# A change to a kernel

A Trainium2 kernel in raw Bass. Each change is traced through the code before it is run; then its result is given, and at the end why.

## The inputs

From the reference program:

~~~python
kernel_name = 'mk_prb_d1_jaxref_r2_11a9bf'
_drawn_inputs = setup_inputs
def setup_inputs(seed: int=0):
    np.random.seed(seed)
    _w = jnp.asarray
    def _L0_attn_setup():
        import jax, jax.numpy as jnp
        import numpy as np
        B, S, E = (2, 1024, 512)
        H, W_SIZE = (16, 128)
        D = E // H
        key = jax.random.key(seed)
        ks = jax.random.split(key, 7)
        std = 1.0 / np.sqrt(E)
        return {'x': jax.random.normal(ks[0], (B, S, E), dtype=jnp.float32), 'Wq': jax.random.normal(ks[1], (E, E), dtype=jnp.float32) * std, 'bq': jax.random.normal(ks[2], (E,), dtype=jnp.float32) * std, 'Wk': jax.random.normal(ks[3], (E, E), dtype=jnp.float32) * std, 'bk': jax.random.normal(ks[4], (E,), dtype=jnp.float32) * std, 'Wv': jax.random.normal(ks[5], (E, E), dtype=jnp.float32) * std, 'bv': jax.random.normal(ks[6], (E,), dtype=jnp.float32) * std}
    _L0_attn_in = _L0_attn_setup()
    def _L0_ffn_setup():
        import math
        import jax, jax.numpy as jnp
        import numpy as np
        CAPACITY_FACTOR = 1.25
        key = jax.random.key(seed)
        ks = jax.random.split(key, 5)
        B, S, H, F, E = (4, 2048, 512, 512, 32)
        scale_in = 1.0 / math.sqrt(H)
        scale_mid = 1.0 / math.sqrt(F)
        return {'x': jax.random.normal(ks[0], (B, S, H), dtype=jnp.float32), 'w_router': jax.random.normal(ks[1], (H, E), dtype=jnp.float32) * scale_in, 'w_gate': jax.random.normal(ks[2], (E, H, F), dtype=jnp.float32) * scale_in, 'w_up': jax.random.normal(ks[3], (E, H, F), dtype=jnp.float32) * scale_in, 'w_down': jax.random.normal(ks[4], (E, F, H), dtype=jnp.float32) * scale_mid}
    _L0_ffn_in = _L0_ffn_setup()
    _d = {'L0_attn_x': _L0_attn_in['x'], 'L0_attn_Wq': _L0_attn_in['Wq'], 'L0_attn_bq': _L0_attn_in['bq'], 'L0_attn_Wk': _L0_attn_in['Wk'], 'L0_attn_bk': _L0_attn_in['bk'], 'L0_attn_Wv': _L0_attn_in['Wv'], 'L0_attn_bv': _L0_attn_in['bv'], 'L0_ffn_w_router': _L0_ffn_in['w_router'], 'L0_ffn_w_gate': _L0_ffn_in['w_gate'], 'L0_ffn_w_up': _L0_ffn_in['w_up'], 'L0_ffn_w_down': _L0_ffn_in['w_down']}
    _x0 = _d['L0_attn_x']
    _d['L0_attn_x'] = jax.random.normal(jax.random.fold_in(jax.random.key(seed), 1), (8, 1024, 512), dtype=_x0.dtype)
    del _x0
    return _d
def setup_inputs(seed=0):
    import zlib
    import numpy as np
    out = dict(_drawn_inputs(seed))
    spreads = {}
    factors = {'L0_attn_Wq': 2.833, 'L0_attn_bq': 8.0, 'L0_attn_bk': 8.0, 'L0_attn_bv': 8.0}
    for name, (base, spread) in spreads.items():
        noise = np.random.default_rng([zlib.crc32(name.encode()), seed]).standard_normal(out[name].shape)
        drawn = base * np.exp(spread * noise) if base else spread * noise
        out[name] = jnp.asarray(drawn.astype(out[name].dtype))
    for name, factor in factors.items():
        out[name] = (out[name] * factor).astype(out[name].dtype)
    return out
~~~

## The kernel

This version passes the check below. Parts that the changes do not touch are left out, as marked.

~~~python
from contextlib import ExitStack
import numpy as np
import concourse.bass as bass
from concourse import mybir
ALU = mybir.AluOpType
ACT = mybir.ActivationFunctionType
F32 = mybir.dt.float32
F32R = mybir.dt.float32r
BF16 = mybir.dt.bfloat16
U32 = mybir.dt.uint32
I32 = mybir.dt.int32
P = 128
class Once:
    def __init__(self, engine):
        self.engine = engine
        self.passed = {}
    def wait_ge(self, sem, value):
        if value > self.passed.get(id(sem), 0):
            self.passed[id(sem)] = value
            self.engine.wait_ge(sem, value)
def build(nc, x, Wq, bq, Wk, bk, Wv, bv, w_router, w_gate, w_up, w_down, out):
    B, S, E = x.shape
    H = 16
    D = E // H
    CH = E // D
# ... lines 26 to 28 left out
    NX, _, FF = w_gate.shape
    CAP = -(-5 * TOK // (4 * NX))
    SLOTS = NX * CAP
    KT = E // P
    QH = 4
    QT = QH * HT
    NQ = TOK // QT
# ... lines 36 to 39 left out
    TPQ = QT // P
# ... lines 41 to 49 left out
    SCALE = float(D) ** -0.5
# ... lines 51 to 70 left out
    for b_ in range(B):
        for t_ in range(NT):
            after = (6, 7, 8, 9, 10, 11, 14, 15)[t_] if b_ < B - 1 else 6 + t_
            late_add_at[(b_ * QB + QB - 1) * NT + after] = b_ * NT + t_
# ... lines 75 to 77 left out
    with ExitStack() as ctx:
        def sem(name):
            return ctx.enter_context(nc.semaphore(name))
        def sb(name, shape, dt=F32, c=None):
# ... lines 82 to 87 left out
        p_proj = ps("p_proj", [P, 2, 512])
        p_misc = ps("p_misc", [P, 512])
        token_of = sb("token_of", [P, NR, NX], U32)
        gate_of = sb("gate_of", [P, NR, NX])
        ident = sb("ident", [P, P])
# ... lines 93 to 95 left out
        def sb1(name, shape, dt=F32):
# ... lines 97 to 107 left out
        xt = sb1("xt", [P, 2, KT, QT], F32R)
        xn = sb1("xn", [P, TPQ, E])
# ... lines 110 to 175 left out
        s_xturn, s_xhi, s_xlo = sem("s_xturn"), sem("s_xhi"), sem("s_xlo")
        s_proj, s_pout, s_phi, s_plo = sem("s_proj"), sem("s_pout"), sem("s_phi"), sem("s_plo")
        s_projv, s_vadd, s_vst = sem("s_projv"), sem("s_vadd"), sem("s_vst")
        s_q = [sem(f"s_q{i}") for i in range(3)]
        s_k = [[sem(f"s_k{i}{j}") for j in range(3)] for i in range(2)]
# ... lines 181 to 183 left out
        s_expl, s_place, s_scatter = sem("s_expl"), sem("s_place"), sem("s_scatter")
# ... lines 185 to 189 left out
        s_far, s_fare, s_dsum, s_den, s_fin, s_add, s_norm = (sem(n) for n in (
            "s_far", "s_fare", "s_dsum", "s_den", "s_fin", "s_add", "s_norm"))
# ... lines 192 to 197 left out
        s_ehi, s_eloD, s_eloP = sem("s_ehi"), sem("s_elo_dve"), sem("s_elo_pool")
        s_xg = [sem(f"s_xg{i}") for i in range(2)]
        s_yb = [sem(f"s_yb{i}") for i in range(2)]
        s_ys = [sem(f"s_ys{i}") for i in range(2)]
        s_xeT, s_xehi, s_xelo = sem("s_xe_turn"), sem("s_xe_hi"), sem("s_xe_lo")
        s_gate, s_up, s_silu, s_hid = sem("s_gate"), sem("s_up"), sem("s_silu"), sem("s_hid")
        s_hhi, s_hlo, s_down, s_y = sem("s_hhi"), sem("s_hlo"), sem("s_down"), sem("s_y")
        ROUTE = 18
        NEWTON = 14
# ... lines 207 to 212 stand in the diff
        def wide(v):
            return v.unsqueeze(2).broadcast_to([P, 4 * QH, D])
        def cols(v):
# ... lines 216 to 221 stand in the diff
            def turn_weights(i):
                w.wait_ge(s_const, N_CONST)
                w.wait_ge(s_wraw[i], 32)
                src = raw_qkv[i].rearrange("p (t e) -> p t e", t=KT)
                for k in range(KT):
                    if i:
                        w.wait_ge(s_whi, KT * (i - 1) + k + 1)
                        w.wait_ge(s_wlo, KT * (i - 1) + k + 1)
                    for f in range(KT):
                        m = e.transpose(turn_banks[k][:, f * P:(f + 1) * P], src[:, f, k * P:(k + 1) * P], ident[:])
                    m.then_inc(s_wturn, 1)
# ... lines 233 to 243 stand in the diff
                w.wait_ge(s_wlo, KT * (which + 1))
                w.wait_ge(s_xhi, TPQ * (q + 1))
# ... lines 246 to 265 stand in the diff
                w.wait_ge(s_xlo, TPQ * (q + 1))
                if q >= 2:
                    w.wait_ge(s_add, 2 * (q - 2) + 1)
                for i in range(2 * KT):
                    k, a = divmod(i, 2)
                    m = e.matmul(p_misc[0:2 * NX, 0:QT], wr_parts[:, k].rearrange("p a n -> p (a n)"), xt[:, a, k, :],
                                 start=i == 0, stop=i == 2 * KT - 1)
                m.then_inc(s_logit, 1)
            def route_turn(q):
                w.wait_ge(s_logT, q + 1)
                if q >= 2:
                    w.wait_ge(s_fare, 2 * (q - 2) + 2)
                for t in range(TPQ):
                    m = e.transpose(p_misc[:, t * 2 * NX:(t + 1) * 2 * NX], logitT[:, t * P:(t + 1) * P],
                                    ident[0:2 * NX, 0:2 * NX])
                m.then_inc(s_logturn, 1)
            def place(q):
                new = q % 2
                w.wait_ge(s_route, ROUTE * q + R_HOT + TPQ - 1)
                if q:
                    w.wait_ge(s_frow, q)
                for t in range(TPQ):
                    terms = ([(ones_bf, seen[:, 1 - new, :])] if q else []) + \
                        [(ones_bf, onehot[:, u, :]) for u in range(t)] + [(tri, onehot[:, t, :])]
                    for i, (a, b) in enumerate(terms):
                        m = e.matmul(p_misc[:, t * NX:(t + 1) * NX], a[:], b, start=i == 0, stop=i == len(terms) - 1)
                m.then_inc(s_place, 1)
            def far_sums(q):
                w.wait_ge(s_v[q % 2], 16 * QH * (q // 2 + 1))
                w.wait_ge(s_route, ROUTE * min(q + 1, NQ - 1) + R_LOGIT)
                w.wait_ge(s_add, 2 * q)
                for t in range(NT):
                    for g in range(QH):
                        cols_g = slice(g * D, (g + 1) * D)
                        m = e.matmul(p_misc[cols_g, 2 * t:2 * t + 2], vn[:, q % 2, t, cols_g], ones2[:],
                                     start=True, stop=True, skip_group_check=True)
                m.then_inc(s_vsum, 1)
            def far_sums_turn(q):
                w.wait_ge(s_vsplit, 2 * q + 2)
                e.transpose(p_misc[0:2 * NT, 0:P], vsum[:].rearrange("p a t -> p (a t)").bitcast(F32),
                            ident[:]).then_inc(s_vturn, 1)
            def scores(s, g):
                q, T = divmod(s, NT)
                first, nj = window(T)
                n = s * QH + g
                row = g * HT
# ... lines 312 to 318 stand in the diff
                e.matmul(p_score[:, g % 2, 0:CH * nj * TT],
                         qn[:, row + T * TT:row + (T + 1) * TT, :].rearrange("p t c -> p (t c)"),
                         ks[q % 2][:, :, row + first * TT:row + (first + nj) * TT],
                         start=True, stop=True).then_inc(s_score, 1)
            def turn_probs(s, jj):
                if s >= NS or (s, jj) not in turn_no:
                    return
                n = turn_no[s, jj]
                w.wait_ge(s_exp, 2 * s + 2)
# ... lines 328 to 330 left out
                for g in range(QH):
                    m = e.transpose(p_turn[:, n % 2, g * P:(g + 1) * P],
                                    prob[:, (s * QH + g) % SR, jj * P:(jj + 1) * P], ident[:])
# ... lines 334 to 339 left out
            def weigh(s):
# ... lines 341 to 348 left out
                for jj in range(nj):
                    for g in range(QH):
                        m = e.matmul(p_att[g * D:(g + 1) * D, col:col + P],
                                     vn[:, q % 2, first + jj, g * D:(g + 1) * D],
# ... lines 353 to 355 left out
            def far_part(s):
# ... lines 357 to 362 left out
                else:
                    w.wait_ge(s_logT, min(q + 2, NQ - 1) + 1)
                    w.wait_ge(s_add, 2 * q + 1)
# ... lines 366 to 368 left out
                for t in range(4):
                    m = e.matmul(p_misc[:, t * P:(t + 1) * P],
                                 far_pick_r[:, t0 + t:t0 + t + 1].broadcast_to([2 * NT, P]), far_rows[:, q % 2, :],
                                 start=True, stop=True)
                m.then_inc(s_far, 1)
            def finish(s):
                q, T = divmod(s, NT)
                h = s // 4
                w.wait_ge(s_att, h + 1)
                w.wait_ge(s_fare, h + 1)
                if T >= 4:
                    w.wait_ge(s_route, ROUTE * min(q + 2, NQ - 1) + R_LOGIT)
# ... lines 381 to 407 stand in the diff
                    route_turn(q + 1)
                if T == 3 and q < NQ:
                    far_sums_turn(q)
                if T == 4 and ahead:
                    place(q + 1)
                turn_probs(s, 0)
                if more:
# ... lines 415 to 420 stand in the diff
                if T == 1 and q > 0 or T == 5:
                    finish(s - 2)
# ... lines 423 to 428 stand in the diff
                rows = tab_rows.rearrange("n (c two) -> n c two", two=2)
                for r in range(NR):
                    for v in range(2):
                        m = e.transpose(p_misc[0:wide_of[r], (2 * r + v) * NX:(2 * r + v + 1) * NX],
                                        rows[:, r * P:r * P + wide_of[r], v], ident[0:NX, 0:NX])
                m.then_inc(s_tabturn, 1)
            def turn_xe(x_, r):
                wd = wide_of[r]
                n = NR * x_ + r
                w.wait_ge(s_xg[x_ % 2], 16 * NR * (x_ // 2 + 1))
                if n:
                    w.wait_ge(s_add, 2 * NQ)
                    w.wait_ge(s_xehi, n)
                    w.wait_ge(s_xelo, n)
                for k in range(KT):
                    m = e.transpose(p_misc[:, k * wd:(k + 1) * wd], xg[0:wd, x_ % 2, r, k * P:(k + 1) * P],
                                    ident[0:wd, 0:wd])
# ... lines 446 to 471 left out
            ybank = [p_proj[:, 0, :], p_proj[:, 1, :], p_att[:]]
            def down(x_):
                i = 3 * x_ + 2
                for r in range(NR):
# ... lines 476 to 480 left out
                    elif n == 2:
                        w.wait_ge(s_att, 2 * NQ)
                    else:
                        w.wait_ge(s_vadd, TPQ * NQ)
                    for j in range(3 * KT):
                        f, (a, b) = j // 3, TERMS[j % 3]
                        w.wait_ge(s_hhi, x_ * KT + f + 1)
                        w.wait_ge(s_hlo, x_ * KT + f + 1)
                        m = e.matmul(ybank[n % 3][0:wd, :], hparts[:, a, f, r * P:r * P + wd],
                                     wsplit[:, i % RS, b, f, :], start=j == 0, stop=j == 3 * KT - 1)
                    m.then_inc(s_down, 1)
# ... lines 492 to 505 stand in the diff
            route_turn(0)
# ... lines 507 to 512 stand in the diff
            step(NS - 2)
            step(NS - 1)
            turn_xe(0, 0)
            step(NS)
            step(NS + 1)
            turn_xe(0, 1)
            turn_xe(0, 2)
            for x_ in range(NX):
# ... lines 521 to 525 left out
        def act_program(engine):
            w = Once(engine)
            e = engine
            def weights_hi(i):
                for k in range(KT):
                    w.wait_ge(s_wturn, KT * i + k + 1)
                    e.activation(wt[:, i, 0, k, :], turn_banks[k], ACT.Copy).then_inc(s_whi, 1)
            def x_hi(tt):
                q, j = divmod(tt, TPQ)
                w.wait_ge(s_xturn, tt + 1)
# ... lines 536 to 542 stand in the diff
                w.wait_ge(s_newton, NEWTON * (q + 1))
                if q:
                    w.wait_ge(s_xturn, tt - TPQ + 1)
                    w.wait_ge(s_xnst[j], 16 * q)
                    w.wait_ge(s_resadd, tt - TPQ + 1)
                e.activation(xn[:, j, :], res[:, tt % XR, :], ACT.Identity, bias=shift[:, j:j + 1],
                             scale=rstd[:, j:j + 1]).then_inc(s_xn, 1)
            def stage_out(q, which, f):
                half = f // 2
                w.wait_ge(s_proj, 2 * KT * q + KT * which + f + 1)
                w.wait_ge(s_wraw[which], 32)
                if which:
                    w.wait_ge(s_q[half], 128 * (q + 1))
                elif q:
                    w.wait_ge(s_k[(q - 1) % 2][half], 128 * ((q - 1) // 2 + 1))
                e.activation(stage[:, 1, f, :], p_proj[:, f % 2, 0:QT], ACT.Identity,
                             bias=bias[:, which, f:f + 1]).then_inc(s_pout, 1)
            def logits_out(q):
                w.wait_ge(s_logit, q + 1)
                e.activation(logitT[:], p_misc[0:2 * NX, 0:QT], ACT.Copy).then_inc(s_logT, 1)
            def router_exp(q):
                w.wait_ge(s_route, ROUTE * q + R_NTOP)
                if q:
                    w.wait_ge(s_route, ROUTE * (q - 1) + R_GATE)
                for t in range(TPQ):
                    a = e.activation(expl[:, t], logit[:, t, :], ACT.Exp, bias=ntop[:, t:t + 1],
                                     accum_out=expsum[:, t:t + 1])
                a.then_inc(s_expl, 1)
            def far_rows_out(q):
                w.wait_ge(s_vturn, q + 1)
                e.activation(far_rows[:, q % 2, :], p_misc[0:2 * NT, 0:P], ACT.Copy).then_inc(s_frow, 1)
            def exps(s, pair):
# ... lines 575 to 577 left out
                two = slice(2 * pair, 2 * pair + 2)
# ... lines 579 to 595 left out
                if n >= PR:
                    w.wait_ge(s_pv, turn_list[n - PR][0] + 1)
                e.activation(probT[:, n % PR, :], p_turn[:, n % 2, :], ACT.Copy).then_inc(s_turned[0], 1)
            def att_out(s):
                w.wait_ge(s_pv, s + 1)
                w.wait_ge(s_fin, s // 4)
                e.activation(attT[:], p_att[:], ACT.Copy).then_inc(s_att, 1)
            def step(s):
                q, T = divmod(s, NT)
# ... lines 605 to 628 stand in the diff
                if T in (5, 6) and q + 2 < NQ:
                    layer_norm((q + 2) * TPQ + T - 5)
            def attention_done():
                w.wait_ge(s_score, NS * QH)
                w.wait_ge(s_masked, NS * QH)
                w.wait_ge(s_plo, 2 * KT * NQ)
                w.wait_ge(s_turn, len(turn_list))
                w.wait_ge(s_turned[1], turned_count[NS - 1, 1])
                w.wait_ge(s_projv, TPQ * NQ)
# ... lines 638 to 661 left out
            def xe_hi(x_, r):
# ... lines 663 to 666 left out
                e.activation(xe[:, x_ % 2, 0, :, r * P:r * P + wd],
                             p_misc[:, 0:KT * wd].rearrange("p (k t) -> p k t", k=KT), ACT.Copy).then_inc(s_xehi, 1)
# ... lines 669 to 679 left out
            weights_hi(0)
            for tt in range(TPQ):
                x_hi(tt)
            for f in range(KT):
                stage_out(0, 0, f)
            weights_hi(1)
            for f in range(KT):
                stage_out(0, 1, f)
            weights_hi(2)
            for tt in range(TPQ, 2 * TPQ):
                layer_norm(tt)
            logits_out(0)
            for tt in range(TPQ, 2 * TPQ):
                x_hi(tt)
            router_exp(0)
            exps(0, 0)
            exps(0, 1)
            for s in range(NS):
                step(s)
            attention_done()
            split_hi(0)
            xe_hi(0, 0)
            step(NS)
            split_hi(1)
            step(NS + 1)
            xe_hi(0, 1)
            split_hi(2)
# ... lines 707 to 717 left out
        def dve_program(engine):
# ... lines 719 to 739 left out
                    w.wait_ge(s_whi, KT * i + k + 1)
                    e.tensor_tensor(wt[:, i, 1, k, :], turn_banks[k], wt[:, i, 0, k, :].bitcast(F32),
                                    ALU.subtract).then_inc(s_wlo, 1)
            def split_router():
                w.wait_ge(s_wr, 16)
                e.tensor_copy(wr_parts[:, :, 0, :], wr[:]).then_inc(s_rsplit, 1)
                w.wait_ge(s_rsplit, 1)
                e.tensor_tensor(wr_parts[:, :, 1, :], wr[:], wr_parts[:, :, 0, :].bitcast(F32),
                                ALU.subtract).then_inc(s_rsplit, 1)
# ... lines 749 to 755 stand in the diff
                w.wait_ge(s_bv, 16)
                w.wait_ge(s_vst, 16 * q)
                e.tensor_tensor(stage_v[:, t, :], p_proj[:, t, :], bias_v[:], ALU.add).then_inc(s_vadd, 1)
            def logits(q):
                both = p_misc[:, 0:TPQ * 2 * NX].rearrange("p (t a n) -> p t a n", t=TPQ, a=2)
                w.wait_ge(s_logturn, q + 1)
                e.tensor_copy(logit_lo[:], both[:, :, 1, :]).then_inc(s_route, 1)
                w.wait_ge(s_route, ROUTE * q + R_LO)
                w.wait_ge(s_expl, q)
# ... lines 765 to 783 left out
            def place(q):
                base, new = ROUTE * q, q % 2
                tiles = slice(q * TPQ, (q + 1) * TPQ)
                w.wait_ge(s_route, base + R_HOT + TPQ - 1)
                if q:
                    e.tensor_tensor(seen[:, new, :], seen[:, 1 - new, :], onehot[:, 0, :],
                                    ALU.add).then_inc(s_route, 1)
                else:
                    e.tensor_copy(seen[:, new, :], onehot[:, 0, :]).then_inc(s_route, 1)
                w.wait_ge(s_route, base + R_SEEN)
                e.tensor_tensor(seen[:, new, :], seen[:, new, :], onehot[:, 1, :], ALU.add).then_inc(s_route, 1)
                w.wait_ge(s_place, q + 1)
                for t in range(TPQ):
                    e.tensor_tensor_reduce(pos_junk[:, t], onehot[:, t, :], p_misc[:, t * NX:(t + 1) * NX], 1.0, 0.0,
                                           ALU.mult, ALU.add, pos[:, t:t + 1]).then_inc(s_route, 1)
                w.wait_ge(s_route, base + R_POS + TPQ - 1)
                e.tensor_scalar(rej[:], pos[:], float(CAP), FAR, ALU.is_gt, ALU.mult).then_inc(s_route, 1)
                e.scalar_tensor_tensor(out=slot_f[:], in0=top_f[:], scalar=float(CAP), in1=pos[:], op0=ALU.mult,
                                       op1=ALU.add).then_inc(s_route, 1)
                w.wait_ge(s_route, base + R_SLOTF)
                e.scalar_tensor_tensor(out=slot_of[:, tiles], in0=slot_f[:], scalar=-1.0, in1=rej[:], op0=ALU.add,
                                       op1=ALU.add).then_inc(s_route, 1)
                w.wait_ge(s_expl, q + 1)
                e.reciprocal(id_gate[:, tiles, 1], expsum[:]).then_inc(s_route, 1)
            def far_split(q):
                src = p_misc[:, 0:2 * NT].rearrange("p (t two) -> p t two", two=2)[:, :, 0]
# ... lines 810 to 838 left out
            def far_weigh(s):
                q, T = divmod(s, NT)
                h, par, t0 = s // 4, q % 2, (T // 4) * 4
                four = slice(t0, t0 + 4)
# ... lines 843 to 846 left out
                e.tensor_tensor(cols(far_e[:]), cols(p_misc[:]), wide(eo), ALU.mult).then_inc(s_fare, 1)
            def far_add(s):
                h = s // 4
                w.wait_ge(s_fin, h + 1)
                w.wait_ge(s_fare, h + 1)
                e.tensor_tensor(far_e[:], p_misc[:], far_e[:], ALU.add).then_inc(s_add, 1)
                q, T = divmod(s, NT)
                par, t0 = q % 2, (T // 4) * 4
                four = slice(t0, t0 + 4)
                w.wait_ge(s_dsum, 2 * h + 2)
                w.wait_ge(s_norm, 4 * h)
                e.reciprocal(tg(rden[:, par, four, :]), tg(den[:, par, four, :])).then_inc(s_den, 1)
# ... lines 859 to 875 stand in the diff
                    place(q + 1)
                if more:
                    masked(s + 1, 2)
                    masked(s + 1, 3)
                if T == 7 and q + 2 < NQ:
                    x_lo((q + 2) * TPQ + 1)
                if q + 2 < NQ:
                    if T == 3:
# ... lines 884 to 892 left out
            def table_out():
                w.wait_ge(s_tabturn, 1)
                for r in range(NR):
                    wd = wide_of[r]
                    e.tensor_copy(token_of[0:wd, r, :], p_misc[0:wd, 2 * r * NX:(2 * r + 1) * NX])
                    d = e.tensor_copy(gate_of[0:wd, r, :], p_misc[0:wd, (2 * r + 1) * NX:(2 * r + 2) * NX])
                d.then_inc(s_token, 1)
            def attention_done():
# ... lines 901 to 903 left out
                w.wait_ge(s_projv, TPQ * NQ)
# ... lines 905 to 922 left out
            def xe_lo(x_, r):
# ... lines 924 to 926 left out
                e.tensor_tensor(xe[:, x_ % 2, 1, :, r * P:r * P + wd],
                                p_misc[:, 0:KT * wd].rearrange("p (k t) -> p k t", k=KT), hi.bitcast(F32),
# ... lines 929 to 939 left out
            ybank = [p_proj[:, 0, :], p_proj[:, 1, :], p_att[:]]
# ... lines 941 to 954 left out
            weights_lo(0)
            for tt in range(TPQ):
                x_lo(tt)
            weights_lo(1)
            weights_lo(2)
            split_router()
            for tt in range(TPQ, 2 * TPQ):
                norm_stats(tt)
            norm_scale(1)
            for t in range(TPQ):
                v_add(0, t)
            for tt in range(TPQ, 2 * TPQ):
                x_lo(tt)
            logits(0)
            choose(0)
            place(0)
            for pair in range(2):
                masked(0, 2 * pair)
                masked(0, 2 * pair + 1)
            for s in range(NS - 2):
                step(s)
            table_out()
            step(NS - 2)
            w.wait_ge(s_projv, TPQ * NQ)
            e.memset(xg[:], 0.0).then_inc(s_clear, 1)
            step(NS - 1)
            attention_done()
# ... lines 982 to 1000 left out
        def pool_program(engine):
# ... lines 1002 to 1008 left out
            made(e.memset(ident[:], 0.0))
            made(e.memset(mask[:], 1.0))
            w.wait_ge(s_const, done)
            made(e.affine_select(out=ident[:], in_=ident[:], compare_op=ALU.not_equal, fill=1.0, base=0,
# ... lines 1013 to 1059 left out
            def residual(tt):
                w.wait_ge(s_xn, tt + 1)
                e.tensor_tensor(res[:, tt % XR, :], res[:, tt % XR, :], xn[:, tt % TPQ, :],
# ... lines 1063 to 1069 left out
                        in_=id_gate[:, tt, :], in_offset=None, bounds_check=SLOTS - 1,
                        oob_is_err=False).then_inc(s_scatter, 16)
            def stage_split(q, which, f):
                n = 2 * KT * q + KT * which + f
                hi, lo = stage[:, 0, f, :], stage[:, 1, f, :]
                w.wait_ge(s_pout, n + 1)
                e.tensor_copy(hi.bitcast(F32R), lo).then_inc(s_phi, 1)
                w.wait_ge(s_phi, n + 1)
                e.tensor_tensor(lo.bitcast(F32R), lo, hi, ALU.subtract).then_inc(s_plo, 1)
# ... lines 1079 to 1085 stand in the diff
                src = q_land[:].bitcast(F32).rearrange("p c (g t) -> p g t c", g=QH)
                dst = qn[:].rearrange("p (g t) c -> p g t c", g=QH)
                e.tensor_copy(dst[:, :, cut, :], src[:, :, cut, :]).then_inc(s_copy, 1)
            def denominators(s):
                q, T = divmod(s, NT)
                h, par, t0 = s // 4, q % 2, (T // 4) * 4
                four = slice(t0, t0 + 4)
                eo = tg(e_out[:, par, four, :])
                total = tg(den[:, par, four, :])
# ... lines 1095 to 1099 left out
            def normalize(s):
# ... lines 1101 to 1103 left out
                w.wait_ge(s_add, h + 1)
# ... lines 1105 to 1112 left out
                for_t = ao[:, t0:t0 + 4, qd * P:(qd + 1) * P].rearrange("p t (g d) -> p t g d", d=D)
                tiles = far_e[:].rearrange("p (t g d) -> p t g d", t=4, g=QH)
                rd = rden[:, par, t0:t0 + 4, :]
                for t in range(4):
                    e.tensor_tensor(for_t[:, t], tiles[:, t], rd[:, t].unsqueeze(2).broadcast_to([P, QH, D]),
                                    ALU.mult).then_inc(s_norm, 1)
            def late_add(s):
                if s not in late_add_at:
                    return
                tt = late_add_at[s]
                r, t = tt % LR, tt % NT
                w.wait_ge(s_late[r], 16 * (tt // LR + 1))
                w.wait_ge(s_norm, 8 * (tt // NT) * QB + 8 * (QB - 1) + (4 if t < 4 else 8))
                e.tensor_tensor(ao[:, t, :], ao[:, t, :], late[:, r, :], ALU.add).then_inc(s_resdone, 1)
# ... lines 1127 to 1137 stand in the diff
                    scatter_slots(q + 1)
                if q + 2 < NQ:
                    if T == 4:
                        newton_steps(q + 2)
                    if T == 7:
                        residual((q + 2) * TPQ)
                if T == 0 and 0 < q < NQ - 1:
                    residual((q + 1) * TPQ + 1)
                if T == 1 and 0 < q <= NQ or T == 5 and q < NQ:
# ... lines 1147 to 1190 left out
            for which in range(2):
                for f in range(KT):
                    stage_split(0, which, f)
# ... lines 1194 to 1221 left out
        def sp_program(engine):
# ... lines 1223 to 1229 left out
            def norm_out(tt):
# ... lines 1231 to 1234 left out
                e.dma_start(xn_rows[tt * P:(tt + 1) * P, :], xn[:, j, :]).then_inc(s_xnst[j], 16)
            def move(q, which, half):
                dst, landed, hi_row, lo_row, _ = landing(q, which)
                w.wait_ge(s_plo, 2 * KT * q + KT * which + 2 * half + 2)
                if which == 0:
                    w.wait_ge(s_copy, 4 * q)
                elif q >= 2:
                    w.wait_ge(s_score, (q - 1) * NT * QH)
                for part, row in ((0, hi_row), (1, lo_row)):
                    for c4 in range(4):
                        e.dma_start(
# ... lines 1246 to 1258 stand in the diff
                            stage_v[:]).then_inc(s_vst, 16)
            def fetch_v(q):
                w.wait_ge(s_vst, 16 * (q + 1))
                if q >= 2:
                    w.wait_ge(s_pv, (q - 1) * NT)
                    w.wait_ge(s_vsum, q - 1)
                heads = v_rows[q * QT:(q + 1) * QT, :].rearrange("(g t) (c d) -> g (t c) d", g=QH, d=D)
                for g in range(QH):
                    e.dma_start(vn[:, q % 2, :, g * D:(g + 1) * D],
                                heads[g].rearrange("(n p) d -> p n d", p=P)).then_inc(s_v[q % 2], 16)
# ... lines 1269 to 1275 left out
                e.dma_start(late[:, r, :], sum_rows[tt * P:(tt + 1) * P, :]).then_inc(s_late[r], 16)
            def late_store(s):
                if s not in late_add_at:
                    return
                tt = late_add_at[s]
                t = tt % NT
                w.wait_ge(s_resdone, tt + 1)
                e.dma_start(out_rows[tt * P:(tt + 1) * P, :], ao[:, t, :]).then_inc(s_store[t], 16)
            def step(s):
# ... lines 1285 to 1303 stand in the diff
                    norm_out((q + 1) * TPQ + 1)
                if T == 0 and 0 < q < NQ - 2:
                    for tt in range((q + 2) * TPQ, (q + 3) * TPQ):
                        load_x(tt)
                late_store(s - 1)
                late_load(s)
            def load_w(i):
                x_, which = divmod(i, 3)
                if i >= RW:
# ... lines 1313 to 1325 left out
                e.dma_start(bias[:, i, :], bm.rearrange("(t p) -> p t", p=P),
                            allow_slow_non_contiguous=True).then_inc(s_wraw[i], 16)
            e.dma_start(bias_v[:], bv.unsqueeze(0).broadcast_to([P, E])).then_inc(s_bv, 16)
            e.dma_start(wr[:], w_router.rearrange("(k p) n -> p k n", p=P)).then_inc(s_wr, 16)
            w.wait_ge(s_const, N_CONST)
            e.dma_start(slot_table.rearrange("(p n) two -> p (n two)", p=P),
                        prob[:, 0, 0:2 * SLOTS // P]).then_inc(s_tab, 16)
            for tt in range(TPQ):
                norm_out(tt)
# ... lines 1335 to 1344 stand in the diff
            for tt in range(TPQ, 2 * TPQ):
                norm_out(tt)
                load_x(tt + TPQ)
            for s in range(NS - 1):
                step(s)
                if s == NS - NT:
                    w.wait_ge(s_scatter, 16 * NTOK)
                    w.wait_ge(s_copy, 4 * NQ)
                    e.dma_start(tab_rows, slot_table.rearrange("(n c) two -> n (c two)", n=NX)).then_inc(s_tabin, 16)
            w.wait_ge(s_projv, TPQ * NQ)
# ... lines 1355 to 1398 left out
    shape = inputs["L0_attn_x"].shape
# ... lines 1400 to 1403 left out
~~~

## The check

Each version is built for the chip and then run in the instruction-level simulator with its race detector on. The run must end, and the outputs must be finite and agree with the reference within bounds. A version can fail by a data race, a semaphore race, a deadlock, NaN or inf, wrong values, a read of memory that it has not written, or a refusal by the build. The simulator fills memory that was never written with NaN and refuses most reads of bytes that still belong to an earlier tile.

## Change 1, to the kernel above

~~~diff
--- before.py
+++ after.py
@@ -207,6 +207,8 @@
         R_LO, R_LOGIT, R_MAX, R_NTOP, R_IDX, R_TOPF, R_HOT, R_SEEN, R_POS, R_REJ, R_SLOTF, R_SLOT, R_GATE = (
             1, 2, 3, 5, 6, 8, 9, 11, 13, 15, 16, 17, 18)
         N_CONST = 25
+        def x_bank(tt):
+            return p_misc[:] if tt >= 2 * TPQ and tt % TPQ else p_proj[:, tt % TPQ, :]
         turn_banks = [p_turn[:, 0, :], p_turn[:, 1, :], p_score[:, 0, :], p_score[:, 1, :]]
         def landing(q, which):
             return (q_land, s_q, 0, 1, 2) if which == 0 else (ks[q % 2], s_k[q % 2], 0, 2, 1)
@@ -216,6 +218,10 @@
             return v.rearrange("p (n d) -> p n d", d=D)
         def tg(v):
             return v.rearrange("p t g -> p (t g)")
+        SPLITS = ((0,), (1, 2), (3,), (4, 5), (6, 7), (), (), ())
+        FIRST = (0, 1)
+        BETWEEN = ((2,), (3, 4), (7, 8), (9, 10), (13, 14, 15), (), (), ())
+        AFTER = ((), (5, 6), (), (11, 12), (), (), (), ())
         def pe_program(engine):
             w = Once(engine)
             e = engine
@@ -233,11 +239,14 @@
             def turn_x(tt):
                 q, j = divmod(tt, TPQ)
                 w.wait_ge(s_xn, tt + 1)
-                w.wait_ge(s_vadd, TPQ * (q - 1) + j + 1)
+                if q < 2 or j == 0:
+                    w.wait_ge(s_vadd, TPQ * (q - 1) + j + 1)
+                else:
+                    w.wait_ge(s_add, 2 * (q - 2) + 1)
                 for k in range(KT):
-                    m = e.transpose(p_proj[:, j, k * P:(k + 1) * P], xn[:, j, k * P:(k + 1) * P], ident[:])
+                    m = e.transpose(x_bank(tt)[:, k * P:(k + 1) * P], xn[:, j, k * P:(k + 1) * P], ident[:])
                 m.then_inc(s_xturn, 1)
-            def project(q, which, f):
+            def project(q, which, f, half):
                 r = f % 2
                 n = 2 * KT * q + KT * which + f
                 w.wait_ge(s_whi, KT * (which + 1))
@@ -246,20 +255,24 @@
                 w.wait_ge(s_xlo, TPQ * (q + 1))
                 if n % (2 * KT) >= 2:
                     w.wait_ge(s_pout, n - 1)
-                for i in range(3 * KT):
+                else:
+                    w.wait_ge(s_vadd, TPQ * q)
+                for i in range(6 * half, 6 * half + 6):
                     k, (a, b) = i // 3, TERMS[i % 3]
                     m = e.matmul(p_proj[:, r, 0:QT], wt[:, which, a, k, f * P:(f + 1) * P], xt[:, b, k, :],
                                  start=i == 0, stop=i == 3 * KT - 1)
-                m.then_inc(s_proj, 1)
-            def project_v(q, t):
+                if half:
+                    m.then_inc(s_proj, 1)
+            def project_v(q, t, half):
                 w.wait_ge(s_whi, 3 * KT)
                 w.wait_ge(s_wlo, 3 * KT)
                 w.wait_ge(s_pout, 2 * KT * (q + 1) - 1 + t)
-                for i in range(3 * KT):
+                for i in range(6 * half, 6 * half + 6):
                     k, (a, b) = i // 3, TERMS[i % 3]
                     m = e.matmul(p_proj[:, t, :], xt[:, a, k, t * P:(t + 1) * P], wt[:, 2, b, k, :],
                                  start=i == 0, stop=i == 3 * KT - 1)
-                m.then_inc(s_projv, 1)
+                if half:
+                    m.then_inc(s_projv, 1)
             def router_products(q):
                 w.wait_ge(s_rsplit, 2)
                 w.wait_ge(s_xhi, TPQ * (q + 1))
@@ -312,7 +325,7 @@
                 w.wait_ge(s_copy, 4 * q + T // 2 + 1)
                 for half in range(2):
                     w.wait_ge(s_k[q % 2][half], 128 * (q // 2 + 1))
-                w.wait_ge(s_k[q % 2][2], 16 * (q // 2 + 1))
+                w.wait_ge(s_k[q % 2][2], 32 * (q // 2 + 1))
                 w.wait_ge(s_whi, 3 * KT)
                 w.wait_ge(s_wlo, 3 * KT)
                 w.wait_ge(s_masked, n - 1)
@@ -381,27 +394,30 @@
                 for t in range(4):
                     m = e.transpose(p_misc[:, t * P:(t + 1) * P], attT[:, t * P:(t + 1) * P], ident[:])
                 m.then_inc(s_fin, 1)
-            def chunk(q, T, n):
+            def piece(q, n):
+                project(q, n // (2 * KT), n // 2 % KT, n % 2)
+            def between(q, T):
                 if q + 1 >= NQ:
                     return
-                if T < 3:
-                    project(q + 1, T // 2, 2 * (T % 2) + n)
-                elif T in (3, 4) and n == 0:
-                    project(q + 1, 1, T - 1)
-                elif T in (5, 6) and n == 0:
-                    project_v(q + 1, T - 5)
+                for n in BETWEEN[T]:
+                    piece(q + 1, n)
+                if T in (5, 6):
+                    project_v(q + 1, T - 5, 0)
+            def after(q, T):
+                if q + 1 < NQ:
+                    for n in AFTER[T]:
+                        piece(q + 1, n)
+                    if T in (5, 6):
+                        project_v(q + 1, T - 5, 1)
             def step(s):
                 q, T = divmod(s, NT)
                 ahead, more = q + 1 < NQ, s + 1 < NS
-                if T == 7 and q + 2 < NQ:
-                    turn_x((q + 2) * TPQ)
                 if more:
                     scores(s + 1, 0)
                     scores(s + 1, 1)
-                chunk(q, T, 0)
-                chunk(q, T, 1)
                 if T == 7 and q + 2 < NQ:
                     turn_x((q + 2) * TPQ + 1)
+                between(q, T)
                 if T == 0 and ahead:
                     router_products(q + 1)
                 if T == 1 and ahead:
@@ -415,6 +431,7 @@
                     scores(s + 1, 2)
                     scores(s + 1, 3)
                 turn_probs(s, 1)
+                after(q, T)
                 weigh_pair(s)
                 if T == 0 and q > 0 or T == 4:
                     far_part(s - 1)
@@ -423,6 +440,11 @@
                 if T == 2 and q < NQ:
                     far_sums(q)
                 turn_probs(s, 2)
+                if T == 6 and q + 2 < NQ:
+                    turn_x((q + 2) * TPQ)
+                if T == 7 and q + 2 < NQ:
+                    for n in FIRST:
+                        piece(q + 2, n)
             def turn_table():
                 w.wait_ge(s_tabin, 16)
                 w.wait_ge(s_add, 2 * NQ - 1)
@@ -492,14 +514,14 @@
             turn_weights(0)
             for tt in range(TPQ):
                 turn_x(tt)
-            for f in range(KT):
-                project(0, 0, f)
-            turn_weights(1)
-            for f in range(KT):
-                project(0, 1, f)
+            for n in range(4 * KT):
+                if n == 2 * KT:
+                    turn_weights(1)
+                piece(0, n)
             turn_weights(2)
             for t in range(TPQ):
-                project_v(0, t)
+                project_v(0, t, 0)
+                project_v(0, t, 1)
             router_products(0)
             for tt in range(TPQ, 2 * TPQ):
                 turn_x(tt)
@@ -507,6 +529,8 @@
             place(0)
             for g in range(QH):
                 scores(0, g)
+            for n in FIRST:
+                piece(1, n)
             for s in range(NS - 2):
                 step(s)
             turn_table()
@@ -536,7 +560,7 @@
                 if q:
                     w.wait_ge(s_projv, TPQ * q)
                     w.wait_ge(s_logit, q)
-                e.activation(xt[:, 0, :, j * P:(j + 1) * P], p_proj[:, j, :].rearrange("p (k t) -> p k t", k=KT),
+                e.activation(xt[:, 0, :, j * P:(j + 1) * P], x_bank(tt).rearrange("p (k t) -> p k t", k=KT),
                              ACT.Copy).then_inc(s_xhi, 1)
             def layer_norm(tt):
                 q, j = divmod(tt, TPQ)
@@ -605,24 +629,28 @@
                 ahead, more = q + 1 < NQ, s + 1 < NS
                 if T == 7 and q + 2 < NQ:
                     x_hi((q + 2) * TPQ)
+                    x_hi((q + 2) * TPQ + 1)
+                if T == 0 and ahead:
+                    stage_out(q + 1, 0, 0)
+                    logits_out(q + 1)
+                if T == 1 and ahead:
+                    stage_out(q + 1, 0, 1)
                 if T == 2 and ahead:
+                    stage_out(q + 1, 0, 3)
                     router_exp(q + 1)
-                if T < 4 and ahead:
-                    stage_out(q + 1, T // 2, 2 * (T % 2))
-                if T == 4 and ahead:
-                    stage_out(q + 1, 1, 3)
-                if T == 0 and ahead:
-                    logits_out(q + 1)
+                if T == 3 and ahead:
+                    stage_out(q + 1, 1, 0)
                 if T == 3 and q < NQ:
                     far_rows_out(q)
-                if T == 7 and q + 2 < NQ:
-                    x_hi((q + 2) * TPQ + 1)
-                if T < 3 and ahead:
-                    stage_out(q + 1, T // 2, 2 * (T % 2) + 1)
+                if T == 4 and ahead:
+                    stage_out(q + 1, 1, 2)
+                    stage_out(q + 1, 1, 3)
                 turned(s, 0)
                 if more:
                     exps(s + 1, 0)
                     exps(s + 1, 1)
+                if T in (1, 3) and ahead:
+                    stage_out(q + 1, T // 2, 2 if T == 1 else 1)
                 if T == 0 and q > 0 or T == 4:
                     att_out(s - 1)
                 turned(s, 2)
@@ -749,7 +777,7 @@
             def x_lo(tt):
                 j = tt % TPQ
                 w.wait_ge(s_xhi, tt + 1)
-                e.tensor_tensor(xt[:, 1, :, j * P:(j + 1) * P], p_proj[:, j, :].rearrange("p (k t) -> p k t", k=KT),
+                e.tensor_tensor(xt[:, 1, :, j * P:(j + 1) * P], x_bank(tt).rearrange("p (k t) -> p k t", k=KT),
                                 xt[:, 0, :, j * P:(j + 1) * P].bitcast(F32), ALU.subtract).then_inc(s_xlo, 1)
             def v_add(q, t):
                 w.wait_ge(s_projv, TPQ * q + t + 1)
@@ -859,17 +887,19 @@
             def step(s):
                 q, T = divmod(s, NT)
                 ahead, more = q + 1 < NQ, s + 1 < NS
+                if T == 6 and ahead:
+                    v_add(q + 1, 0)
                 if more:
                     masked(s + 1, 0)
                     masked(s + 1, 1)
                 if T == 1 and q > 0 or T == 5:
                     far_weigh(s - 2)
+                if T == 7 and ahead:
+                    v_add(q + 1, 1)
                 if T == 7 and q + 2 < NQ:
                     x_lo((q + 2) * TPQ)
                 if T == 2 and ahead:
                     choose(q + 1)
-                if T in (5, 6) and ahead:
-                    v_add(q + 1, T - 5)
                 if T == 1 and ahead:
                     logits(q + 1)
                 if T == 4 and ahead:
@@ -1079,7 +1109,7 @@
             def copy_q(q, j):
                 for half in range(2):
                     w.wait_ge(s_q[half], 128 * (q + 1))
-                w.wait_ge(s_q[2], 16 * (q + 1))
+                w.wait_ge(s_q[2], 32 * (q + 1))
                 if q:
                     w.wait_ge(s_score, ((q - 1) * NT + 2 * j + 2) * QH)
                 cut = slice(j * 2 * TT, (j + 1) * 2 * TT)
@@ -1127,11 +1157,9 @@
             def step(s):
                 q, T = divmod(s, NT)
                 ahead = q + 1 < NQ
-                if ahead and T < 3:
-                    for f in range(2 * (T % 2), 2 * (T % 2) + 2):
-                        stage_split(q + 1, T // 2, f)
-                if ahead and T in (3, 4):
-                    stage_split(q + 1, 1, T - 1)
+                if ahead:
+                    for n in SPLITS[T]:
+                        stage_split(q + 1, n // KT, n % KT)
                 if ahead and T >= 4:
                     copy_q(q + 1, T - 4)
                 if T == 4 and ahead:
@@ -1246,13 +1274,13 @@
                             dst[row * D:(row + 1) * D, 8 * half + c4:8 * half + c4 + 5:4, :].bitcast(F32),
                             stage[c4 * D:(c4 + 1) * D, part, 2 * half:2 * half + 2, :],
                         ).then_inc(landed[half], 16)
-            def double(q, which):
+            def double(q, which, half):
                 dst, landed, hi_row, _, again = landing(q, which)
                 n = q + 1 if which == 0 else q // 2 + 1
-                for half in range(2):
-                    w.wait_ge(landed[half], 128 * n)
-                e.dma_start(dst[again * D:(again + 1) * D, :, :].bitcast(F32),
-                            dst[hi_row * D:(hi_row + 1) * D, :, :].bitcast(F32)).then_inc(landed[2], 16)
+                of = slice(8 * half, 8 * half + 8)
+                w.wait_ge(landed[half], 128 * n)
+                e.dma_start(dst[again * D:(again + 1) * D, of, :].bitcast(F32),
+                            dst[hi_row * D:(hi_row + 1) * D, of, :].bitcast(F32)).then_inc(landed[2], 16)
             def store_v(q):
                 w.wait_ge(s_vadd, TPQ * (q + 1))
                 e.dma_start(v_rows[q * QT:(q + 1) * QT, :].rearrange("(t p) e -> p t e", p=P),
@@ -1285,19 +1313,23 @@
                 q, T = divmod(s, NT)
                 ahead = q + 1 < NQ
                 if ahead:
+                    if T == 1:
+                        move(q + 1, 0, 0)
                     if T == 2:
-                        double(q + 1, 0)
-                    if T == 6:
-                        double(q + 1, 1)
-                    if T == 7:
-                        fetch_v(q + 1)
-                if ahead:
-                    if T < 3:
-                        move(q + 1, T // 2, T % 2)
+                        move(q + 1, 0, 1)
+                    if T == 3:
+                        double(q + 1, 0, 0)
+                        double(q + 1, 0, 1)
+                        move(q + 1, 1, 0)
                     if T == 4:
                         move(q + 1, 1, 1)
-                    if T == 6:
+                    if T == 5:
+                        double(q + 1, 1, 0)
+                        double(q + 1, 1, 1)
+                    if T == 7:
                         store_v(q + 1)
+                if T == 0 and 0 < q < NQ:
+                    fetch_v(q)
                 if T == 7 and q + 2 < NQ:
                     norm_out((q + 2) * TPQ)
                 if T == 0 and 0 < q < NQ - 1:
@@ -1335,10 +1367,12 @@
                 load_x(tt + TPQ)
             for half in range(2):
                 move(0, 0, half)
-            double(0, 0)
+            double(0, 0, 0)
+            double(0, 0, 1)
             for half in range(2):
                 move(0, 1, half)
-            double(0, 1)
+            double(0, 1, 0)
+            double(0, 1, 1)
             store_v(0)
             w.wait_ge(s_wlo, KT)
             fetch_v(0)
~~~

### Trace

1. Hunks in order.
 - `x_bank`: odd tiles with tt >= 4 move from `p_proj[:,1]` to `p_misc`.
 - Tables `SPLITS`, `FIRST`, `BETWEEN`, `AFTER`.
 - `turn_x`: an odd tile of q >= 2 waits `s_add` instead of `s_vadd`.
 - `project`, `project_v`: cut into halves of six matmuls, increment only on half 1; `project` at n%8 < 2 waits `s_vadd` TPQ*q.
 - `scores`: `s_k[..][2]` target 32 per turn, was 16.
 - TensorE `chunk` becomes `piece`/`between`/`after`; `turn_x` of the even tile at T=6, the odd at T=7; `FIRST` at T=7.
 - TensorE start: pieces 0..15, then `piece(1, n)` for 0 and 1.
 - ScalarE `x_hi` and VectorE `x_lo` read `x_bank`; ScalarE `stage_out` order moves.
 - VectorE `v_add(q+1,0)` at T=6, `v_add(q+1,1)` at T=7.
 - GpSimd `copy_q` waits 32; splits follow `SPLITS`.
 - SP: `double` by halves; `move`, `double`, `store_v`, `fetch_v` shift.

2. Coverage of the pieces. `FIRST` 0,1; T0: 2; T1: 3,4 then 5,6; T2: 7,8; T3: 9,10 then 11,12; T4: 13,14,15. All 16 occur once, in order. Project index n//2 is 0..7, with `which` = n//8 and f = n//2%4. Block 1 gets `FIRST` at the start, block q+2 gets it at (q,7) under `q + 2 < NQ`, so block NQ-1 is served from q = NQ-3. Closed.

3. Are split accumulation groups disturbed? Halves run i = 0..5 and 6..11, with `start=i == 0` and `stop=i == 11`. Index 1 (bank 1) is open from T0 to T1, index 3 (bank 1) T1 to T2, index 4 (bank 0) T2 to T3, index 6 (bank 0) T3 to T4. The Trainium skill says a start clears the written bits of the whole bank in the quadrants written, so another start in the same bank would spoil the sum. Between each pair only the partner's pieces and other banks are written: T1 has 3 before 4, T3 has 11 before 12. `project_v(q+1,0)` opens and closes bank 0 at T5, `project_v(q+1,1)` bank 1 at T6. The odd x tile is in `p_misc`. Closed.

4. Reuse of `p_proj`. Index >= 2 waits `s_pout` n-1, so index n-2 of the same bank is evacuated. Index 0 of q+2 waits `s_vadd` 2(q+2), which covers both `v_add` of q+1, and `s_xhi`, `s_xlo` 2(q+3), which cover the readers of the x tile in bank 0. Index 1 has the same waits. `project_v(q+1,0)` waits pout 8(q+2)-1, so index 6, the last bank 0 user; t=1 waits all eight. `turn_x` of the even tile waits vadd 2(q+1)+1, the read of bank 0. At q=0 and 1, `x_bank` gives `p_proj` and the old wait is kept. Closed.

5. Reuse of `p_misc`. `turn_x((q+2)*2+1)` waits `s_add` 2q+1. `finish` at T5 handles s-2 = (q,3), h = 2q, and `far_add` reads that result and raises `s_add` to 2q+1. Earlier users in the block (logits, place, far sums, far part) precede that finish on TensorE, and `far_add` also waits `s_fare` and `s_fin` of that h. The next writer is `router_products(q+2)` at (q+1,0), which waits `s_xlo` 2(q+3), raised by the last reader. `far_part` then waits `s_logT`. ScalarE reads first and VectorE waits `s_xhi`, so no bank collision. The printed lines do not show where VectorE calls `far_add`; the T2 wait `s_add` 2q in `far_sums` shows the T0/T1 one is reached by then, and the T5 one is its counterpart. No contrary evidence is printed.

6. `xt` is single. `x_hi(q+2)` waits `s_projv` 2(q+2), raised at T6, and `s_logit` q+2, raised at T0. All index 0..7 projections precede on TensorE. `x_lo` follows `x_hi`. Closed.

7. Cycle at T7? TensorE: scores 0,1, `turn_x` odd, turn_probs 0, scores 2,3, turn_probs 1, `FIRST`. ScalarE: both `x_hi` first; the second needs only the odd turn, which needs `s_xn` from `layer_norm` at T6. VectorE: masked 0,1, `v_add`, `x_lo` even, then masked 2,3, `x_lo` odd. turn_probs(s,0) needs exps of s, made in the previous step. `FIRST` needs `x_lo` odd, behind masked 3, behind scores 3, which TensorE has issued. At T6 the even turn needs `layer_norm` from T5 and `v_add(q+1,0)`, first on VectorE at T6, whose projection ended at T5. No cycle.

8. Cycle in T0..T4? ScalarE emits indices 0 | 1, 2 | 3 | 4, 5 | 6, 7, matching `s_pout` order. T1: index 1 needs piece 3, early on TensorE; piece 4 needs pout of index 0 from T0; piece 6 after turn_probs 1 needs pout of index 1, emitted first. Index 2 after exps needs piece 5, placed after scores 3, which feeds those exps. T2: index 3 needs piece 7; piece 8 needs index 2. T3: index 4 needs piece 9; piece 12 needs index 4; index 5 needs piece 11. T4: piece 14 needs index 5, emitted at T3. Closed.

9. `stage` reuse. `which`=1 waits `s_q[half]` 128(q+2), so `move(q+1,0,half)`. Index 4 at T3 needs half 0, issued at SP T1 after plo of index 1, which GpSimd reaches at T1. Index 6 at T4 needs half 1, issued at SP T2 after split 3 of T2. `which`=0 waits the k moves of the previous block. Splits (0),(1,2),(3),(4,5),(6,7) are in order and only wait for that same step's ScalarE output. `move(q+1,1,0)` at SP T3 waits split 5, and T4 waits split 7. Closed.

10. `double` by halves. `move` writes columns 8half+c4 and +4, so c4 = 0..3 fills 8half..8half+7, the slice `of`. Each waits its own `landed[half]`, 8 DMAs x 16 = 128. The two DMAs share `landed[2]`. The Trainium skill warns that an intermediate count of a shared semaphore proves nothing; both waits use the full 32 per turn. For q the next doubles follow moves waiting `s_copy`, for k moves waiting `s_score`, so no later increment can fill an earlier wait. Closed.

11. V path. `store_v(q+1)` at T7 waits vadd 2(q+2); VectorE reaches it after masked 1. `fetch_v(q)` at (q,0) waits `s_vst` 16(q+1), keeps the old `s_pv` and `s_vsum` waits, and precedes `late_store(s-1)`. TensorE's weigh of block q may stall on `s_v`, but SP at T7 and T0 needs nothing after that weigh. `v_add(q+1)` waits `s_vst` 16(q+1), raised by the store from (q-1,7). The last fetch is q = NQ-1 and the first is in the prologue. Closed.

12. Start and tail. The prologue runs pieces 0..15 with `turn_weights(1)` at 8, as before; `piece(1,0)` waits xhi, xlo 4 and vadd 2, all issued before exps or logits on their engines. Steps NS and NS+1 have `ahead` false. Names `SPLITS`, `FIRST`, `BETWEEN` and `AFTER` stand in `build`, visible to all programs.

13. Weighing. No fault found. The riskiest new access is the odd x tile in `p_misc`, closed before by `w.wait_ge(s_add, 2 * (q - 2) + 1)` and after by the `s_xlo` wait in `router_products`. The remaining risk is the unprinted position of `far_add` and other left-out waits. The forecast is a pass.

Verdict before the run: it passes the check (chance of passing: 86 in 100).

### Result

The version passed the check. It also gave the right result on a Trainium2 chip.

## Why change 1 passed

A near version failed with a data race:

~~~text
PsumBankConflict: PSUM bank conflict (core 0): DVE READ(p_misc) and the earlier PE WRITE(p_misc) both use PSUM bank 7, partitions 0-31, and nothing orders them: the earlier instruction is PE instruction #197 and engine DVE is only synchronized with PE instructions through #189.
Prior Instruction I-276 :  PE Matmult out=[dt.float32@p_misc_set+384:[[512, 128], [1, 128]]] in=[dt.float32@ident_set:[[128, 128], [1, 128]], dt.float32@xn_set+896:[[1024, 128], [1, 128]]] start_tensor_calc=True stop_tensor_calc=True is_transpose=True tile_size=(128, 128) tile_position=(0, 0)  update:S[s_xturn]++1
[cut]
~~~

From that version to this one (the hunks that bear on the fault; 2 others are left out):

~~~diff
--- before.py
+++ after.py
@@ -208,5 +208,6 @@
             1, 2, 3, 5, 6, 8, 9, 11, 13, 15, 16, 17, 18)
         N_CONST = 25
-        turned_x = [p_proj[:, 0, :], p_misc[:]]
+        def x_bank(tt):
+            return p_misc[:] if tt >= 2 * TPQ and tt % TPQ else p_proj[:, tt % TPQ, :]
         turn_banks = [p_turn[:, 0, :], p_turn[:, 1, :], p_score[:, 0, :], p_score[:, 1, :]]
         def landing(q, which):
@@ -239,10 +240,10 @@
                 q, j = divmod(tt, TPQ)
                 w.wait_ge(s_xn, tt + 1)
-                if j == 0:
-                    w.wait_ge(s_vadd, TPQ * (q - 1) + 1)
-                elif q >= 2:
+                if q < 2 or j == 0:
+                    w.wait_ge(s_vadd, TPQ * (q - 1) + j + 1)
+                else:
                     w.wait_ge(s_add, 2 * (q - 2) + 1)
                 for k in range(KT):
-                    m = e.transpose(turned_x[j][:, k * P:(k + 1) * P], xn[:, j, k * P:(k + 1) * P], ident[:])
+                    m = e.transpose(x_bank(tt)[:, k * P:(k + 1) * P], xn[:, j, k * P:(k + 1) * P], ident[:])
                 m.then_inc(s_xturn, 1)
             def project(q, which, f, half):
@@ -523,8 +524,8 @@
                 project_v(0, t, 1)
             router_products(0)
+            for tt in range(TPQ, 2 * TPQ):
+                turn_x(tt)
             route_turn(0)
             place(0)
-            for tt in range(TPQ, 2 * TPQ):
-                turn_x(tt)
             for g in range(QH):
                 scores(0, g)
@@ -560,5 +561,5 @@
                     w.wait_ge(s_projv, TPQ * q)
                     w.wait_ge(s_logit, q)
-                e.activation(xt[:, 0, :, j * P:(j + 1) * P], turned_x[j].rearrange("p (k t) -> p k t", k=KT),
+                e.activation(xt[:, 0, :, j * P:(j + 1) * P], x_bank(tt).rearrange("p (k t) -> p k t", k=KT),
                              ACT.Copy).then_inc(s_xhi, 1)
             def layer_norm(tt):
@@ -777,5 +778,5 @@
                 j = tt % TPQ
                 w.wait_ge(s_xhi, tt + 1)
-                e.tensor_tensor(xt[:, 1, :, j * P:(j + 1) * P], turned_x[j].rearrange("p (k t) -> p k t", k=KT),
+                e.tensor_tensor(xt[:, 1, :, j * P:(j + 1) * P], x_bank(tt).rearrange("p (k t) -> p k t", k=KT),
                                 xt[:, 0, :, j * P:(j + 1) * P].bitcast(F32), ALU.subtract).then_inc(s_xlo, 1)
             def v_add(q, t):
~~~

The easiest place to break is the odd x tile, because `p_misc` also carries router logits, slot positions and far sums. `x_bank` sends a tile there only when `tt >= 2 * TPQ and tt % TPQ`. `turn_x` then waits `w.wait_ge(s_add, 2 * (q - 2) + 1)`. That count comes from `far_add`, which waits for the `s_fare` that `far_weigh` raises at T == 5. So it stands on VectorE after `place`, whose reads of `p_misc` come at T == 4. The next writer, `router_products`, waits on `s_xlo`.

The near version used `turned_x = [p_proj[:, 0, :], p_misc[:]]` for every odd tile and waited only under `elif q >= 2`. Tile 3 (q = 1) had no wait for readers of `p_misc` and followed `place(0)`. The message prints `p_misc_set+384`, `xn_set+896` and `s_xturn`: j = 1, k = 3. Counting TensorE's matmuls and transposes gives 189 through `place(0)` and 197 at the end of `turn_x(3)`. The VectorE read is likely `tensor_tensor_reduce` in `place(0)`, which waits only for `s_place`. The message names only `DVE READ(p_misc)`.

Here tile 3 goes to `p_proj[:, 1, :]` behind `s_vadd` 2. The deciding rule comes from the message: accesses by two engines to one PSUM bank and quadrant must be ordered. The PSUM page says the same.

The trace in hindsight. The forecast was right. Step 4 decides the near version's fault: "At q=0 and 1, `x_bank` gives `p_proj` and the old wait is kept". Step 5 covers the tiles from q = 2 on. Step 5 rested partly on the unprinted call of `far_add`. The printed `far_weigh(s - 2)` at T == 5, with the `s_fare` wait inside `far_add`, bounds that position, and the pass agrees. The pass also agrees with the no-cycle findings of steps 7 to 9 and with the V path of step 11, which leaned on unprinted waits. The correct chip run is separate evidence for the result, but shows no ordering by itself.

To carry over. When a tile moves to a PSUM bank that other work shares, check the prologue tiles separately: a wait guarded by `q >= 2` leaves them unordered against that bank's other readers unless another wait covers those reads.
